# A change to a kernel

A Trainium2 kernel in raw Bass. Each change is traced through the code before it is run; then its result is given, and at the end why.

## The inputs

From the reference program:

~~~python
kernel_name = 'mk_cond_resid_d2_seqx_r4_60f772'
~~~

The reference program's inputs, by name, type and shape:

~~~text
x: float32 [4, 512, 512]
cond_2048: float32 [4, 512]
L0_cond_W_emb: float32 [512, 1024]
L0_cond_b_emb: float32 [1024]
L0_cond_g_norm: float32 [512]
L0_cond_W_qkv: float32 [512, 1536]
L0_cond_g_q: float32 [32]
L0_cond_g_k: float32 [32]
L0_cond_W_out: float32 [512, 512]
L1_cond_W_ih: float32 [512, 1536]
L1_cond_W_hh: float32 [512, 1536]
L1_cond_b_ih: float32 [1536]
L1_cond_b_hh: float32 [1536]
~~~

## The kernel

This version passes the check below. Parts that the changes do not touch are left out, as marked.

~~~python
from contextlib import ExitStack
import concourse.bass as bass
from concourse import mybir
ALU = mybir.AluOpType
ACT = mybir.ActivationFunctionType
F32 = mybir.dt.float32
F32R = mybir.dt.float32r
AX_X = mybir.AxisListType.X
P = 128
B, T, D = 4, 512, 512
HEADS = 16
DH = D // HEADS
KT = D // P
TT = T // P
G = HEADS // 4
EPS = 1e-6
BLK = P // B
QD = 32
N_TILES = G * TT
N_QUADS = G * TT
LAG = 6
ALL_TILES = B * N_TILES
ALL_QUADS = B * N_QUADS
N_SLOTS = ALL_QUADS + LAG + 1
N_BLK = T // BLK
RING = 36
HIST = 16
ENTRY = 3 * 17
GCOL = 3 * P
LEAD = 12
WAVE = 8
FETCH_LEAD = 17
ADD = 8
def attention_gru_kernel(nc, x, cond, W_emb, b_emb, g_norm, W_qkv, g_q, g_k, W_out,
                         W_ih, W_hh, b_ih, b_hh, out):
    with ExitStack() as ctx:
        def sb(name, shape):
            return ctx.enter_context(nc.sbuf_tensor(name, shape, F32))
        def sem(name):
            return ctx.enter_context(nc.semaphore(name))
# ... lines 41 to 43 left out
        wout = sb("wout", [P, KT, D])
# ... lines 45 to 52 left out
        b_hid = sb("b_hid", [P, GCOL])
        x1T = sb("x1T", [P, KT, B, T])
        wemb = x1T[:].rearrange("p k b t -> p (k b t)")[:, 0:KT * 2 * D].rearrange("p (k n) -> p k n", k=KT)
        xb = sb("xb", [P, TT, D])
        xT = sb("xT", [P, 2, KT, T])
# ... lines 58 to 62 left out
        qk_ms = sb("qk_ms", [P, 2, 8])
        qk_rs = sb("qk_rs", [P, 2, 8])
        qn = sb("qn", [P, 2, 2 * P])
        norm_qk = sb("norm_qk", [P, 2, 2 * P])
        negmax = sb("negmax", [P, 2, 4])
        sums = sb("sums", [P, 2, 4])
# ... lines 69 to 76 stand in the diff
        hist_flat = xb_flat[:, D:D + HIST * ENTRY]
        gate_cols = lambda ap, g, j: ap.rearrange("p (g c j x) -> p g c j x", c=KT, j=4, x=QD)[:, g, :, j, :]
        rT = sb("rT", [P, P])
        znT = sb("znT", [P, 2, P])
        r_pair = sb("r_pair", [P, 16, 2])
        z_trip = sb("z_trip", [P, 16, 3])
        with ExitStack() as attention_only:
            xnT = attention_only.enter_context(nc.sbuf_tensor("xnT", [P, 2, KT, T], F32))
            xr = attention_only.enter_context(nc.sbuf_tensor("xr", [P, TT, D], F32))
# ... lines 86 to 88 left out
            probs = attention_only.enter_context(nc.sbuf_tensor("probs", [P, 4, T], F32))
            probsT = attention_only.enter_context(nc.sbuf_tensor("probsT", [P, 4, TT, P], F32))
            embT = sq[:, 0, :]
        seeds = sb("seeds", [P, RING, GCOL])
        gi_spill = nc.dram_tensor("gi_spill", (2, B, P, GCOL), F32, kind="Internal").ap()
        ps = ctx.enter_context(nc.psum_tensor("ps", [P, 8, 512], F32))
# ... lines 95 to 101 stand in the diff
        def piece_of(slot):
            b, u = divmod(slot, N_TILES)
            if not 0 <= slot < ALL_TILES:
# ... lines 105 to 127 stand in the diff
            "ssq_done", "rstd_done", "xr_ready", "xn_ps", "xnT_dve", "xnT_act", "x_ps",
            "xT_ready", "out_sent", "pool_waited",
            "proj_done", "sq_done", "ss_done", "recip_done", "half_ready", "norm_done", "ms_done", "qkms_done", "qkrs_done", "qn_done", "tqk_done", "qkT_ready",
            "s_done", "max_done", "exp_done", "pt_done", "ptev_dve", "ptev_act",
            "rexp_done", "rtr_done", "r_ready", "pv_done", "oT_ready", "ox_ready", "y_done", "x1_ready",
# ... lines 133 to 139 stand in the diff
        def arguments(step, half):
            return ps[:, step_banks(step)[1 + half], 2 * P:2 * P + 16]
        def seed_parts(block_no, wave):
            first = (block_no * BLK + wave * WAVE) % RING
            count = min(WAVE, RING - first)
            done = wave * WAVE
# ... lines 146 to 155 left out
        def elements(step, half):
            first = step % HIST * ENTRY + 3 + 24 * half
            return hist_flat[:, first:first + 24]
        def next_elements(step, half):
            first = (step + 1) % HIST * ENTRY + 3 + 24 * half - 1
            return hist_flat[:, first:first + 24]
        def fetch(queue, n, wave, j):
            for first, done, count in seed_parts(n, wave):
                rows = slice(QD * j + done, QD * j + done + count)
                queue.dma_start(seeds[QD * j:QD * j + B, first:first + count, 0:2 * P],
                                gi_spill[n % 2, :, rows, 0:2 * P]).then_inc(ld_gi[wave], 16)
                queue.dma_start(seeds[QD * j + B:QD * j + 2 * B, first:first + count, 2 * P:3 * P],
                                gi_spill[n % 2, :, rows, 2 * P:3 * P]).then_inc(ld_gi[wave], 16)
        block = ctx.enter_context(nc.Block())
        @block.sync
        def _(sp):
# ... lines 172 to 184 left out
            for j in range(4):
                quarter = slice(QD * j, QD * j + QD)
                for tile, source in ((b_in, b_ih), (b_hid, b_hh)):
                    sp.dma_start(tile[quarter, :].rearrange("p (n x) -> p n x", x=QD),
                                 source.rearrange("(n j x) -> j n x", j=4, x=QD)[j].partition_broadcast(QD)
                                 ).then_inc(ld_bias, 16)
            for b in range(B):
                sp.wait_ge(s["xT_ready"], (b * KT + KT))
                sp.wait_ge(s["xr_ready"], b * TT + TT)
                if b < B - 1:
                    sp.dma_start(xb[:], x[b + 1].rearrange("(t p) f -> p t f", p=P)).then_inc(ld_x, 16)
            def spill(n, b):
                sp.wait_ge(s["gi_evac"], B * n + b + 1)
                if n >= 2 and b == 0:
                    for wave in range(4):
                        sp.wait_ge(ld_gi[wave], gi_landed(n - 2, wave))
                sp.dma_start(gi_spill[n % 2, b], gi_image[:, b, :]).then_inc(st_gi, 16)
# ... lines 202 to 222 stand in the diff
                    if due == 0:
                        sp.wait_ge(st_gi, 16 * B * (n + 1))
                    sp.wait_ge(s["seeded"], step + 2)
                    fetch(sp, n, wave, j)
# ... lines 227 to 230 left out
            sp.wait_ge(s["rows_ready"], KT * N_BLK)
            sp.dma_start(out[:, T - BLK:T, :], out_rows).then_inc(st_out, 16)
            sp.wait_ge(st_out, 16 * B * (N_BLK - 1) + 16)
        @block.gpsimd
        def _(pool):
            def await_on_pool(semaphore, value):
                pool.wait_ge(semaphore, value)
                pool.sem_inc(s["pool_waited"], 1)
# ... lines 239 to 243 left out
            def rms_of_rows(batch):
                await_on_pool(s["ssq_done"], (batch + 1))
                nc.gpsimd.tensor_scalar(ms[:], ssq[:], D * EPS, None, ALU.add).then_inc(s["ms_done"], 1)
                await_on_pool(s["ms_done"], (batch + 1))
# ... lines 248 to 257 stand in the diff
                if 0 <= n < ALL_TILES:
                    await_on_pool(s["ss_done"], n + 1)
                    nc.gpsimd.tensor_scalar(qk_ms[:, n % 2], qk_ss[:, n % 2], DH * EPS, None, ALU.add).then_inc(s["qkms_done"], 1)
                    await_on_pool(s["qkms_done"], n + 1)
                    nc.gpsimd.tensor_tensor(qk_rs[:, n % 2], qk_ms[:, n % 2], half_neg[:], ALU.pow).then_inc(s["qkrs_done"], 1)
                    await_on_pool(s["qkrs_done"], n + 1)
                    nc.gpsimd.tensor_tensor(norm_qk[:, n % 2].rearrange("p (a h d) -> p a h d", a=2, d=DH),
                                            g_row[:].unsqueeze(2).broadcast_to([P, 2, 4, DH]),
                                            qk_rs[:, n % 2, :].rearrange("p (a h) -> p a h", a=2).unsqueeze(3).broadcast_to([P, 2, 4, DH]),
                                            ALU.mult).then_inc(s["norm_done"], 1)
                    if n % N_TILES == 8 and n // N_TILES < B - 1:
                        rms_of_rows(n // N_TILES + 1)
                if 0 <= done < LAST_GROUP and done % TT == TT - 1:
# ... lines 271 to 290 stand in the diff
                return nc.tensor.transpose(dst, src, ident[:])
            pe.wait_ge(ld_cond, 16 * 3)
            pe.wait_ge(s["ident_ready"], 1)
            rows = N_COND + N_BEMB + N_GN
            nc.tensor.transpose(ps[:, VECTORS_BANK, 0:rows], vectors[0:rows, :], ident[0:rows, 0:rows]).then_inc(s["vectors_ps"], 1)
            pe.wait_ge(ld_x, 16)
            pe.wait_ge(ld_x_first, 16)
            for c in range(KT):
                for t in range(TT):
                    last = transpose(ps[:, X_BANKS[c], P * t:P * t + P], xb[:, t, P * c:P * c + P])
                last.then_inc(s["x_ps"], 1)
            pe.wait_ge(s["cond_ready"], 1)
            pe.wait_ge(s["bank_zero"], 1)
            for k in range(KT):
                pe.wait_ge(ld_emb[k], 16)
                for j in range(4):
                    last = nc.tensor.matmul(ps[QD * j:QD * j + B, EMB_BANK, 0:2 * P], condT[:, k, :],
# ... lines 308 to 310 left out
            for c in range(KT):
                if SC[c] == EMB_BANK:
                    pe.wait_ge(s["embT_done"], 1)
                for t in range(TT):
                    if c == 0:
                        pe.wait_ge(s["xr_ready"], t + 1)
                    last = transpose(ps[:, SC[c], P * t:P * t + P], xr[:, t, P * c:P * c + P])
                last.then_inc(s["xn_ps"], 1)
            pe.wait_ge(ld_wqkv_first, 48)
            def await_piece(slot):
                piece = piece_of(slot)
                if piece is not None:
                    kind, b, c = piece
                    if kind == "x":
# ... lines 325 to 332 stand in the diff
                        pe.wait_ge(s["xnT_act"], 2 * b + c // 2 + 1)
            def transpose_qk(i):
                if i == 0:
                    pe.wait_ge(s["xT_ready"], KT)
                else:
                    pe.wait_ge(s["qkT_ready"], i)
                await_piece(i + 1)
                pe.wait_ge(s["qn_done"], i + 1)
                for a in range(2):
                    last = transpose(ps[:, PM, P * a:P * a + P], qn[:, i % 2, P * a:P * a + P])
# ... lines 343 to 354 stand in the diff
                first, width = (0, 2 * P) if gates == GATES_RZ else (2 * P, P)
                for j in range(4):
                    last = nc.tensor.matmul(ps[QD * j:QD * j + QD, bank, first:first + width],
                                            x1T[:, k, b, BLK * block_no:BLK * block_no + BLK],
# ... lines 359 to 361 left out
            def gi_piece(n, b, i, bank):
                for k, gates in PIECES[i]:
                    last = gi_part(k, gates, b, n, bank)
                if i == 5:
                    last.then_inc(s["gi_done"], 1)
            def last_slots(slot, parts):
                if slot in (GI0_SLOT, GI0_SLOT + 1, GI0_SLOT + 2, Y0_SLOT + 1):
                    b = B - 1 if slot > Y0_SLOT else slot - GI0_SLOT
# ... lines 370 to 376 stand in the diff
                        gi_piece(0, b, i, PM)
                elif slot == Y0_SLOT:
                    if 0 in parts:
# ... lines 380 to 390 stand in the diff
                if kind == "x":
                    for t in range(TT):
                        last = transpose(ps[:, PM, P * t:P * t + P], xb[:, t, P * c:P * c + P])
                    last.then_inc(s["x_ps"], 1)
                elif kind == "xn":
                    pe.wait_ge(s["xr_ready"], b * TT + TT)
# ... lines 397 to 408 stand in the diff
                    out_projection(b, c, PM)
            for slot in range(N_SLOTS):
                n, i, m = slot, slot - 2, slot - LAG
                def transpose_rexp():
                    pe.wait_ge(s["rexp_done"], m)
                    transpose(ps[:, PJ[slot % 2], 3 * P:4 * P], rexp[:]).then_inc(s["rtr_done"], 1)
                def project(k):
                    b, tile = divmod(n, N_TILES)
                    g, t = divmod(tile, TT)
# ... lines 418 to 424 stand in the diff
                    if q == 0:
                        pe.wait_ge(s["qkT_ready"], TT * g + TT)
                    for hh in range(4):
                        if m == 0:
                            pass
                        elif hh < 2:
                            pe.wait_ge(s["ptev_dve"], 2 * m - 1 + hh)
                        else:
                            pe.wait_ge(s["ptev_act"], 2 * m - 3 + hh)
# ... lines 434 to 443 stand in the diff
                        pe.wait_ge(s["oT_ready"], g + 1)
                    elif m - 1 > LAST_GROUP:
                        pe.wait_ge(s["oq_ready"], q)
                    pe.wait_ge(s["ptev_dve"], 2 * m)
                    pe.wait_ge(s["ptev_act"], 2 * m)
                    for kc in range(TT):
                        for hh in range(4):
                            last = nc.tensor.matmul(
                                ps[QD * hh:QD * hh + QD, PO, P * q:P * q + P],
# ... lines 453 to 459 stand in the diff
                    if n % N_TILES == 0:
                        pe.wait_ge(s["xnT_dve"], 2 * (n // N_TILES) + 2)
                        pe.wait_ge(s["xnT_act"], 2 * (n // N_TILES) + 2)
# ... lines 463 to 469 left out
                for hh in range(4):
                    if 0 <= m < ALL_QUADS:
                        pe.wait_ge(s["exp_done"], 4 * m + hh + 1)
# ... lines 473 to 482 stand in the diff
                if slot < LAG and 0 <= i:
                    transpose_qk(i)
                if piece_of(slot) is not None:
                    run_piece(slot)
            pe.wait_ge(ld_whh, 16)
            def hidden_side(bank, gates, chunks, step, half):
                for k in (2 * half, 2 * half + 1):
                    first = step % HIST * ENTRY + 3 * (1 + B * k) + 1
                    for j in range(4):
                        weights = whh[:, k, :].rearrange("p (g c j x) -> p g c j x", c=KT, j=4, x=QD)[:, gates, chunks, j, :]
                        last = nc.tensor.matmul(ps[QD * j:QD * j + B, bank, 0:P],
# ... lines 494 to 496 left out
            R_GATE, ZN_GATES = 0, slice(1, 3)
            ALL_CHUNKS, CHUNKS_A, CHUNKS_B = slice(0, 4), slice(0, 2), slice(2, 4)
            def open_banks(banks):
                for bank in banks:
                    for j in range(4):
# ... lines 502 to 513 stand in the diff
                                            x1T[:, c, b, BLK * m:BLK * m + BLK], ident[:], start=True, stop=True,
                                            tile_position=(0, BLK * b))
                return last
            for step in range(T):
                m, u = divmod(step, BLK)
                r_bank, zna_bank, znb_bank = step_banks(step)
                pe.wait_ge(s["h_a"], step + 1)
                pe.wait_ge(s["seeded"], step + 1)
# ... lines 522 to 528 left out
                if step in gi_steps:
                    n, b, i = gi_steps[step]
                    if i == 0:
# ... lines 532 to 551 stand in the diff
                        if m + 1 == N_BLK:
                            pe.wait_ge(s["rows_ready"], KT * (m - 1))
                        else:
                            pe.wait_ge(s["gi_evac"], B * (m + 2))
                    rows_of_block(m - 1, u - 15).then_inc(s["rows_ps"], 1)
            pe.wait_ge(s["out_added"], T // ADD)
# ... lines 558 to 561 left out
        def _(act):
            act.dma_start(vectors[0:N_COND, :], cond.rearrange("b (k p) -> (b k) p", p=P)).then_inc(ld_cond, 16)
            act.dma_start(vectors[N_COND:N_COND + N_BEMB, :], b_emb.rearrange("(c p) -> c p", p=P)).then_inc(ld_cond, 16)
            act.dma_start(vectors[N_COND + N_BEMB:N_COND + N_BEMB + N_GN, :], g_norm.rearrange("(c p) -> c p", p=P)).then_inc(ld_cond, 16)
            act.dma_start(g_row[:, 0, :], g_q.partition_broadcast(P)).then_inc(ld_g, 16)
            act.dma_start(g_row[:, 1, :], g_k.partition_broadcast(P)).then_inc(ld_g, 16)
            def sum_squares(part):
                for t in part:
                    last = nc.scalar.activation(xr[:, t, :], xb[:, t, :], ACT.Square, accum_out=ssq[:, t:t + 1])
# ... lines 571 to 593 left out
            for slot in range(N_SLOTS):
# ... lines 595 to 605 left out
                if piece is not None:
                    kind, b, c = piece
# ... lines 608 to 611 left out
                def evacuate_qk(i):
                    g, t = divmod(i, TT)
                    act.wait_ge(s["tqk_done"], i + 1)
                    nc.scalar.activation(qkT[:, g % 2, :, P * t:P * t + P],
                                         ps[:, PM, 0:2 * P].rearrange("p (a t) -> p a t", a=2),
                                         ACT.Copy).then_inc(s["qkT_ready"], 1)
                if 3 <= slot <= LAG:
                    evacuate_qk(slot - 3)
                if 0 <= m - 1 < ALL_QUADS:
                    g, q = divmod(m - 1, TT)
# ... lines 622 to 631 stand in the diff
                                             accum_out=sums[:, m % 2, hh:hh + 1]).then_inc(s["exp_done"], 1)
                    for hh in (2, 3):
                        act.wait_ge(s["pt_done"], 4 * m + hh + 1)
                        nc.scalar.activation(probsT[:, hh, :, :].rearrange("p k q -> p (k q)"), ps[:, SC[hh], :],
                                             ACT.Copy).then_inc(s["ptev_act"], 1)
                b, u = divmod(slot, N_TILES)
                if b < B - 1 and u in (7, 8):
                    act.wait_ge(ld_x, 16 * (b + 2))
                    sum_squares((0, 1) if u == 7 else (2, 3))
            def seed(step):
                r_bank, zna_bank, znb_bank = step_banks(step)
                nc.scalar.activation(ps[:, r_bank, 0:P], seeds[:, step % RING, 0:P], ACT.Copy)
                nc.scalar.activation(ps[:, zna_bank:znb_bank + 1, 0:P].rearrange("p h (g n) -> p h g n", g=2),
                                     seeds[:, step % RING, P:3 * P].rearrange("p (g h n) -> p h g n", g=2, h=2),
                                     ACT.Copy).then_inc(s["seeded"], 1)
            def copy_rows(c):
# ... lines 648 to 654 stand in the diff
            act.wait_ge(s["pairs_ready"], 1)
            act.wait_ge(ld_gi[0], gi_landed(0, 0))
            seed(0)
            seed(1)
            for step in range(T):
# ... lines 660 to 673 left out
                if step + 2 < T:
                    if (step + 2) % WAVE == 0:
                        wave = (step + 2) // WAVE % 4
# ... lines 677 to 689 left out
        def _(dve):
            dve.sem_inc(s["oT_ready"], 1)
# ... lines 692 to 707 left out
            nc.vector.tensor_tensor(mod_all[:].rearrange("p b c -> p c b"), embT.rearrange("p (c x) -> p c x", x=QD)[:, :, 0:B],
                                    bembT[:].unsqueeze(2).broadcast_to([P, 2 * KT, B]), ALU.add).then_inc(s["mod_sum"], 1)
            dve.wait_ge(s["mod_sum"], 1)
            nc.vector.tensor_tensor(mod_all[:, :, 0:KT], mod_all[:, :, 0:KT], gnT[:].unsqueeze(1).broadcast_to([P, B, KT]),
                                    ALU.mult).then_inc(s["mod_ready"], 1)
            dve.wait_ge(s["mod_ready"], 1)
            def scaled_rows(b, c, bank):
                dve.wait_ge(s["xn_ps"], b * KT + c + 1)
                nc.vector.tensor_scalar(xnT[:, b % 2, c, :], ps[:, bank, :], mod_all[:, b, c:c + 1],
                                        mod_all[:, b, KT + c:KT + c + 1], ALU.mult, ALU.add).then_inc(s["xnT_dve"], 1)
            def residual(b, c, bank):
# ... lines 719 to 738 stand in the diff
                if n > 0 and b == 0:
                    dve.wait_ge(st_gi, 16 * B * n)
                nc.vector.tensor_tensor(gi_image[:, b, :], ps[:, bank, 0:GCOL], b_in[:],
                                        ALU.add).then_inc(s["gi_evac"], 1)
            def prepare_recurrence():
# ... lines 744 to 749 stand in the diff
                dve.wait_ge(s["hid_n_ready"], 1)
                nc.vector.tensor_copy(hist[:, 0, 1:17, 1], condT[:].rearrange("p k b -> p (k b)"))
                nc.vector.memset(z_trip[:, :, 1], -1.0).then_inc(s["pairs_ready"], 1)
            for c in (0, 2):
                scaled_rows(0, c, SC[c])
            def over_qk_rms(j):
# ... lines 756 to 758 left out
                nc.vector.tensor_tensor(qn[:, j % 2, :], ps[:, pj(j), 0:2 * P], norm_qk[:, j % 2, :], ALU.mult).then_inc(s["qn_done"], 1)
            for slot in range(N_SLOTS):
# ... lines 761 to 768 left out
                if piece is not None:
                    kind, b, c = piece
                    if kind == "xn" and c % 2 == 0:
# ... lines 772 to 785 stand in the diff
                        nc.vector.reduce_max(negmax[:, m % 2, hh:hh + 1], ps[:, SC[hh], :], AX_X,
                                             negate=True).then_inc(s["max_done"], 1)
                    if m > LAST_GROUP:
                        normalize_last(m - 1 - LAST_GROUP)
                    if slot == Y0_SLOT + 1:
                        evacuate_gi(0, B - 1, PM)
                    for hh in (0, 1):
                        dve.wait_ge(s["pt_done"], 4 * m + hh + 1)
                        nc.vector.tensor_copy(probsT[:, hh, :, :].rearrange("p k q -> p (k q)"),
                                              ps[:, SC[hh], :]).then_inc(s["ptev_dve"], 1)
                    dve.wait_ge(s["exp_done"], 4 * m + 4)
# ... lines 797 to 799 left out
                if 0 <= m < ALL_QUADS:
# ... lines 801 to 803 left out
                    nc.vector.tensor_copy(rexp[:].rearrange("p (h d) -> p h d", d=DH),
                                          recip[:].unsqueeze(2).broadcast_to([P, 4, DH])).then_inc(s["rexp_done"], 1)
                if 0 <= m - 1 < LAST_GROUP and (m - 1) % TT == TT - 1:
# ... lines 807 to 834 stand in the diff
                x1_part = x1T[:].rearrange("p c b t -> p (c b) t")[:, :, first:first + ADD]
                if entries + ADD <= HIST:
# ... lines 837 to 839 left out
                for lo, hi, entry in pieces:
                    h_part = hist[:, entry:entry + hi - lo, 1:17, 1].rearrange("p t e -> p e t")
                    last = nc.vector.tensor_tensor(x1_part[:, :, lo:hi], x1_part[:, :, lo:hi], h_part, ALU.add)
                last.then_inc(s["out_added"], 1)
            for step in range(T):
# ... lines 845 to 849 left out
                def candidate(half):
                    first = 16 * half
# ... lines 852 to 874 left out
                dve.wait_ge(s["zb_done"], step + 1)
                new_state(1).then_inc(s["h_b"], 1)
# ... lines 877 to 884 stand in the diff
                    add_out(step - 1 - ADD)
            dve.wait_ge(s["h_a"], T + 1)
            dve.wait_ge(s["h_b"], T + 1)
            add_out(T - ADD)
# ... lines 889 to 905 left out
~~~

## The check

Each version is built for the chip and then run in the instruction-level simulator with its race detector on. The run must end, and the outputs must be finite and agree with the reference within bounds. A version can fail by a data race, a semaphore race, a deadlock, NaN or inf, wrong values, a read of memory that it has not written, or a refusal by the build. The simulator fills memory that was never written with NaN and refuses most reads of bytes that still belong to an earlier tile.

## Change 1, to the kernel above

~~~diff
--- before.py
+++ after.py
@@ -69,8 +69,9 @@
         recip = sb("recip", [P, 4])
         rexp = sb("rexp", [P, P])
         rT_sb = sb("rT_sb", [P, 2, T])
-        oT = sb("oT", [P, 2, G, T])
+        oT = sb("oT", [P, G, T])
         gi_image = sb("gi_image", [P, B, GCOL])
+        blank = sb("blank", [P, GCOL])
         xb_flat = xb[:].rearrange("p a b -> p (a b)")
         out_rows = xb_flat[:, 0:D]
         hist = xb_flat[:, D:D + HIST * ENTRY].rearrange("p (t e s) -> p t e s", e=17, s=3)
@@ -95,7 +96,6 @@
         SC, PO, PJ, PM = (0, 1, 2, 3), 4, (5, 6), 7
         pj = lambda n: SC[n] if n < 4 else PJ[n % 2]
         X_SLOT, Y_SLOT, XN_SLOT = 2, 7, 11
-        LATE = (2, 3)
         LAST_GROUP = ALL_QUADS - TT
         GI0_SLOT, Y0_SLOT = ALL_TILES + 1, LAST_GROUP + LAG + 2
         EARLY_RING = 2 * WAVE
@@ -105,23 +105,18 @@
                 return None
             if b >= 1 and X_SLOT <= u < X_SLOT + KT:
                 return "x", b, u - X_SLOT
-            if b >= 1 and b - 1 not in LATE and Y_SLOT <= u < Y_SLOT + KT:
+            if b >= 1 and Y_SLOT <= u < Y_SLOT + KT:
                 return "y", b - 1, u - Y_SLOT
-            if b - 1 in LATE and u == Y_SLOT:
-                return "y0", b - 1, 0
             if b < B - 1 and XN_SLOT <= u < XN_SLOT + KT:
                 return "xn", b + 1, u - XN_SLOT
             return None
-        FULL_Y = KT * (B - len(LATE))
-        LATE_Y = {1: (1, 2), 2: (1, 3), 4: (2, 2), 5: (2, 3), 8: (3, 2), 9: (3, 3)}
-        late_index = {m: i for i, m in enumerate(LATE_Y)}
-        Y_STEP = 12
+        FULL_Y = KT * (B - 1)
         X_BANKS = (PO, PJ[0], PJ[1], PM)
         EMB_BANK, VECTORS_BANK = SC[3], SC[2]
         N_COND, N_BEMB, N_GN = B * KT, 2 * KT, KT
         GI_BANKS, ROW_BANK = (6, 7), 7
-        (ld_cond, ld_emb0, ld_emb1, ld_emb2, ld_emb3, ld_wqkv_first, ld_wqkv_rest, ld_x_first, ld_wout, ld_wih, ld_whh, ld_bias, ld_gi0, ld_gi1, ld_gi2, ld_gi3, ld_x, ld_g, st_gi, st_out) = (
-            sem(n) for n in ("ld_cond", "ld_emb0", "ld_emb1", "ld_emb2", "ld_emb3", "ld_wqkv_first", "ld_wqkv_rest", "ld_x_first", "ld_wout", "ld_wih", "ld_whh", "ld_bias", "ld_gi0", "ld_gi1", "ld_gi2", "ld_gi3",
+        (ld_cond, ld_emb0, ld_emb1, ld_emb2, ld_emb3, ld_wqkv_first, ld_wqkv_rest, ld_x_first, ld_blank, ld_blank_rest, ld_wout, ld_wih, ld_whh, ld_bias, ld_gi0, ld_gi1, ld_gi2, ld_gi3, ld_x, ld_g, st_gi, st_out) = (
+            sem(n) for n in ("ld_cond", "ld_emb0", "ld_emb1", "ld_emb2", "ld_emb3", "ld_wqkv_first", "ld_wqkv_rest", "ld_x_first", "ld_blank", "ld_blank_rest", "ld_wout", "ld_wih", "ld_whh", "ld_bias", "ld_gi0", "ld_gi1", "ld_gi2", "ld_gi3",
                              "ld_x", "ld_g", "st_gi", "st_out"))
         s = {n: sem(n) for n in (
             "ident_zero", "ident_ready", "vectors_ps", "cond_ready", "emb_done", "bank_zero", "embT_done", "mod_sum", "mod_ready", "gk_ready",
@@ -133,7 +128,7 @@
             "bias_ready", "hid_n_ready", "pairs_ready", "banks_open", "gi_done", "gi_evac", "seeded", "h_a", "h_b",
             "r_sum", "zna_sum", "znb_sum", "rT_ready", "znaT_ready", "znbT_ready", "r_ready_gru", "va_done", "vb_done",
             "za_done", "zb_done", "na_done", "nb_done", "out_added", "rows_ps", "rows_ready",
-            "oq_ready", "ox_last", "y_late", "x1_late", "seeds_early", "seeds_rest")}
+            "oq_ready", "ox_last", "blank_ready")}
         def step_banks(step):
             first = 3 * (step % 2)
             return first, first + 1, first + 2
@@ -202,21 +197,32 @@
             def send_rows(m, b):
                 sp.wait_ge(s["rows_ready"], KT * (m + 1))
                 sp.dma_start(out[b, m * BLK:m * BLK + BLK, :], out_rows[BLK * b:BLK * b + BLK, :]).then_inc(st_out, 16)
+            def fill(first, end, landed):
+                sp.dma_start(seeds[:, first:end, :], blank[:].unsqueeze(1).broadcast_to([P, end - first, GCOL])).then_inc(landed, 16)
+            sp.wait_ge(s["blank_ready"], 1)
+            sp.wait_ge(s["proj_done"], ALL_TILES)
+            fill(0, EARLY_RING, ld_blank)
             for b in range(B):
                 spill(0, b)
             sp.wait_ge(st_gi, 16 * B)
-            sp.wait_ge(s["seeds_early"], 1)
+            sp.wait_ge(ld_blank, 16)
             for j in (0, 1):
                 fetch(sp, 0, 0, j)
             for j in range(4):
                 fetch(sp, 0, 1, j)
             spill(1, 0)
-            sp.wait_ge(s["seeds_rest"], 1)
-            for wave in (2, 3):
-                for j in range(4):
-                    fetch(sp, 0, wave, j)
+            sp.wait_ge(s["pv_done"], ALL_QUADS)
+            sp.wait_ge(s["ptev_act"], 2 * ALL_QUADS)
+            sp.wait_ge(s["exp_done"], 4 * ALL_QUADS)
             for step in range(T):
                 m, u = divmod(step, BLK)
+                if step in (1, 2, 3, 4, 5):
+                    sp.wait_ge(s["seeded"], step + 2)
+                    fill(EARLY_RING + 4 * (step - 1), EARLY_RING + 4 * step, ld_blank_rest)
+                if 7 <= step < 15:
+                    if step == 7:
+                        sp.wait_ge(ld_blank_rest, 16 * 5)
+                    fetch(sp, 0, 2 + (step - 7) // 4, (step - 7) % 4)
                 if step in fetch_steps:
                     n, due = fetch_steps[step]
                     wave, j = divmod(due, 4)
@@ -248,10 +254,6 @@
                 nc.gpsimd.tensor_tensor(rstd[:], ms[:], half_neg[:, 0:TT], ALU.pow).then_inc(s["rstd_done"], 1)
             await_on_pool(s["half_ready"], 1)
             rms_of_rows(0)
-            def clear_seeds(first, end):
-                nc.gpsimd.memset(seeds[:, first:end, 0:2 * P], 0.0)
-                return nc.gpsimd.tensor_copy(seeds[:, first:end, 2 * P:3 * P],
-                                             b_hid[:, 2 * P:3 * P].unsqueeze(1).broadcast_to([P, end - first, P]))
             await_on_pool(s["gk_ready"], 1)
             for slot in range(N_SLOTS + 1):
                 n, done = slot - 1, slot - LAG - 2
@@ -271,20 +273,16 @@
                     b, g = divmod(done // TT, G)
                     await_on_pool(s["oT_ready"], b * G + g + 2)
                     await_on_pool(s["xT_ready"], b * KT + KT)
-                    nc.gpsimd.tensor_tensor(xT[:, b % 2, g, :], xT[:, b % 2, g, :], oT[:, b % 2, g, :], ALU.add).then_inc(s["ox_ready"], 1)
+                    nc.gpsimd.tensor_tensor(xT[:, b % 2, g, :], xT[:, b % 2, g, :], oT[:, g, :], ALU.add).then_inc(s["ox_ready"], 1)
                 if done >= LAST_GROUP:
                     q = done - LAST_GROUP
                     tokens = slice(P * q, P * q + P)
                     await_on_pool(s["oq_ready"], q + 1)
-                    nc.gpsimd.tensor_tensor(xT[:, 1, G - 1, tokens], xT[:, 1, G - 1, tokens], oT[:, 1, G - 1, tokens],
+                    nc.gpsimd.tensor_tensor(xT[:, 1, G - 1, tokens], xT[:, 1, G - 1, tokens], oT[:, G - 1, tokens],
                                             ALU.add).then_inc(s["ox_last"], 1)
                 if slot == ALL_TILES + 1:
                     await_on_pool(s["proj_done"], ALL_TILES)
                     pool.dma_start(whh[:], W_hh.rearrange("(k p) n -> p k n", p=P)).then_inc(ld_whh, 16)
-                    await_on_pool(ld_bias, 16 * 8)
-                    clear_seeds(0, EARLY_RING).then_inc(s["seeds_early"], 1)
-            await_on_pool(s["pv_done"], ALL_QUADS)
-            clear_seeds(EARLY_RING, RING).then_inc(s["seeds_rest"], 1)
         @block.tensor
         def _(pe):
             def transpose(dst, src):
@@ -325,8 +323,6 @@
                         pe.wait_ge(s["xT_ready"], b * KT + c + 1)
                     elif kind == "y":
                         pe.wait_ge(s["x1_ready"], b * KT + c + 1)
-                    elif kind == "y0":
-                        pe.wait_ge(s["x1_ready"], FULL_Y + 1)
                     elif c % 2 == 0:
                         pe.wait_ge(s["xnT_dve"], 2 * b + c // 2 + 1)
                     else:
@@ -343,12 +339,12 @@
                 last.then_inc(s["tqk_done"], 1)
             def out_projection(b, c, bank):
                 for k in range(KT):
-                    last = nc.tensor.matmul(ps[:, bank, :], wout[:, k, P * c:P * c + P], oT[:, b % 2, k, :],
+                    last = nc.tensor.matmul(ps[:, bank, :], wout[:, k, P * c:P * c + P], oT[:, k, :],
                                             start=(k == 0), stop=(k == KT - 1))
                 last.then_inc(s["y_done"], 1)
             def quarter_projection(b, q, c, k, bank):
                 return nc.tensor.matmul(ps[:, bank, P * c:P * c + P], wout[:, k, P * c:P * c + P],
-                                        oT[:, b % 2, k, P * q:P * q + P], start=(k == 0), stop=(k == KT - 1))
+                                        oT[:, k, P * q:P * q + P], start=(k == 0), stop=(k == KT - 1))
             GATES_RZ, GATE_N = slice(0, 2), 2
             PIECES = [[(k, GATES_RZ)] for k in range(KT)] + [[(0, GATE_N), (1, GATE_N)], [(2, GATE_N), (3, GATE_N)]]
             def gi_part(k, gates, b, block_no, bank):
@@ -370,7 +366,7 @@
                     if 0 in parts:
                         pe.wait_ge(ld_wih, 16)
                         pe.wait_ge(s["qkT_ready"], ALL_TILES)
-                        pe.wait_ge(s["x1_ready"], FULL_Y + 1 + (b == B - 1))
+                        pe.wait_ge(s["x1_ready"], FULL_Y + (b == B - 1))
                         if b > 0:
                             pe.wait_ge(s["gi_evac"], b)
                     for i in parts:
@@ -380,11 +376,17 @@
                         pe.wait_ge(ld_wout, 16)
                         pe.wait_ge(s["oq_ready"], 1)
                         pe.wait_ge(s["gi_evac"], B - 1)
-                    for c in [p for p in parts if p < KT]:
+                    for c in [p // 2 if p < 3 else p - 1 for p in parts if p not in (1, 5)]:
                         for k in range(KT):
                             last = quarter_projection(B - 1, 0, c, k, PM)
                         if c == KT - 1:
                             last.then_inc(s["y_done"], 1)
+            def last_quarter(q, bank):
+                pe.wait_ge(s["oq_ready"], q + 1)
+                for c in range(KT):
+                    for k in range(KT):
+                        last = quarter_projection(B - 1, q, c, k, bank)
+                last.then_inc(s["y_done"], 1)
             def run_piece(slot):
                 kind, b, c = piece_of(slot)
                 pe.wait_ge(s["qkT_ready"], slot - 1)
@@ -397,12 +399,6 @@
                     for t in range(TT):
                         last = transpose(ps[:, PM, P * t:P * t + P], xr[:, t, P * c:P * c + P])
                     last.then_inc(s["xn_ps"], 1)
-                elif kind == "y0":
-                    pe.wait_ge(s["oT_ready"], b * G + G + 1)
-                    for c in range(KT):
-                        for k in range(KT):
-                            last = quarter_projection(b, 0, c, k, PM)
-                    last.then_inc(s["y_done"], 1)
                 else:
                     pe.wait_ge(ld_wout, 16)
                     pe.wait_ge(s["oT_ready"], b * G + G + 1)
@@ -418,7 +414,7 @@
                     return nc.tensor.matmul(ps[:, pj(n), 0:3 * P], xnT[:, b % 2, k, P * t:P * t + P],
                                             wqkv[:, k, :].rearrange("p (a g n) -> p a g n", a=3, g=G)[:, :, g, :],
                                             start=(k == 0), stop=(k == KT - 1))
-                if 0 <= m - 1 and (i < ALL_TILES or m == ALL_QUADS):
+                if 0 <= m - 1 and (i < ALL_TILES - 2 or m == ALL_QUADS):
                     transpose_rexp()
                 if 0 <= m < ALL_QUADS:
                     g, q = divmod(m, TT)
@@ -434,10 +430,8 @@
                         head = slice(DH * hh, DH * hh + DH)
                         nc.tensor.matmul(ps[:, SC[hh], :], qkT[head, g % 2, 0, P * q:P * q + P], qkT[head, g % 2, 1, :],
                                          start=True, stop=True, tile_position=(DH * hh, 0)).then_inc(s["s_done"], 1)
-                        if hh == 0 and i >= ALL_TILES:
-                            transpose_rexp()
-                if slot >= LAG and i < ALL_TILES:
-                    transpose_qk(i)
+                if i >= ALL_TILES - 2 and m < ALL_QUADS:
+                    transpose_rexp()
                 if 0 <= m - 1 < ALL_QUADS:
                     g, q = divmod(m - 1, TT)
                     if q == 0:
@@ -453,7 +447,11 @@
                                 v_sb[:, g % G, kc, QD * hh:QD * hh + QD], probsT[:, hh, kc, :],
                                 start=(kc == 0), stop=(kc == TT - 1), tile_position=(0, QD * hh))
                     last.then_inc(s["pv_done"], 1)
-                last_slots(slot, range(6) if slot == Y0_SLOT + 1 else (0,))
+                if slot >= LAG and i < ALL_TILES:
+                    transpose_qk(i)
+                last_slots(slot, (0, 1))
+                if slot == Y0_SLOT + 1:
+                    last_slots(slot, range(2, 6))
                 if n < ALL_TILES:
                     if n == TT:
                         pe.wait_ge(ld_wqkv_rest, 48)
@@ -473,10 +471,18 @@
                         for kc in range(TT):
                             last = transpose(ps[:, SC[hh], P * kc:P * kc + P], probs[:, hh, P * kc:P * kc + P])
                         last.then_inc(s["pt_done"], 1)
-                    if n < ALL_TILES and hh == 1:
+                    if n < ALL_TILES and hh == 0:
                         project(1)
-                    if slot != Y0_SLOT + 1:
-                        last_slots(slot, ((1,), (2,), (3,), (4, 5))[hh])
+                    if slot != Y0_SLOT + 1 and hh == 1:
+                        last_slots(slot, (2,))
+                    if slot != Y0_SLOT + 1 and hh == 3:
+                        last_slots(slot, (3, 4, 5))
+                if slot == Y0_SLOT + 1:
+                    pe.wait_ge(s["gi_evac"], B)
+                    last_quarter(1, PM)
+                if slot == Y0_SLOT + 2:
+                    last_quarter(2, SC[2])
+                    last_quarter(3, SC[3])
                 if n < ALL_TILES:
                     project(2)
                     project(3).then_inc(s["proj_done"], 1)
@@ -502,12 +508,13 @@
                         last = nc.tensor.matmul(ps[QD * j:QD * j + B, bank, 0:P], ident[:, 0:B], ident[:],
                                                 start=True, stop=True, tile_position=(0, QD * j))
                 return last
-            open_banks(SC)
             pe.wait_ge(s["r_ready"], ALL_QUADS)
+            pe.wait_ge(s["x1_ready"], FULL_Y + 3)
+            open_banks((0, 1, 2, 4, 5))
             for i in range(6):
                 gi_piece(1, 0, i, GI_BANKS[0])
-            pe.wait_ge(s["oq_ready"], TT)
-            open_banks((PO, PJ[0])).then_inc(s["banks_open"], 1)
+            pe.wait_ge(s["x1_ready"], FULL_Y + 4)
+            open_banks((3,)).then_inc(s["banks_open"], 1)
             def rows_of_block(m, c):
                 for b in range(B):
                     last = nc.tensor.matmul(ps[BLK * b:BLK * b + BLK, ROW_BANK, P * c:P * c + P],
@@ -532,20 +539,7 @@
                         pe.wait_ge(s["gi_evac"], B * n + b - 1)
                         if b == 1 and n >= 3:
                             pe.wait_ge(s["rows_ready"], KT * (n - 2))
-                        if b == 0 and n - 2 in LATE_Y:
-                            pe.wait_ge(s["x1_late"], late_index[n - 2] + 1)
-                        if b == LATE[0] and n >= TT and n % TT == 0:
-                            pe.wait_ge(s["x1_late"], len(LATE) * (n // TT))
                     gi_piece(n, b, i, GI_BANKS[b % 2])
-                if m in LATE_Y and Y_STEP <= u < Y_STEP + 8:
-                    q, b = LATE_Y[m]
-                    c, half = divmod(u - Y_STEP, 2)
-                    if u == Y_STEP:
-                        pe.wait_ge(s["gi_evac"], B * (m + 1) + 3)
-                    for k in (2 * half, 2 * half + 1):
-                        last = quarter_projection(b, q, c, k, GI_BANKS[0])
-                    if u == Y_STEP + 7:
-                        last.then_inc(s["y_late"], 1)
                 if m > 0 and 15 <= u < 15 + KT:
                     if u == 15:
                         pe.wait_ge(s["out_added"], BLK // ADD * m)
@@ -622,10 +616,10 @@
                     act.wait_ge(s["rtr_done"], m)
                     nc.scalar.activation(rT_sb[:, g % 2, P * q:P * q + P], ps[:, PJ[slot % 2], 3 * P:4 * P],
                                          ACT.Copy).then_inc(s["r_ready"], 1)
-                if slot >= LAG and i < ALL_TILES:
-                    evacuate_qk(i)
                 if 0 <= m < ALL_QUADS:
                     for hh in range(4):
+                        if hh == 1 and i < ALL_TILES:
+                            evacuate_qk(i)
                         act.wait_ge(s["max_done"], 4 * m + hh + 1)
                         nc.scalar.activation(probs[:, hh, :], ps[:, SC[hh], :], ACT.Exp,
                                              bias=negmax[:, m % 2, hh:hh + 1],
@@ -648,7 +642,7 @@
                 nc.scalar.activation(out_rows[:, P * c:P * c + P], ps[:, ROW_BANK, P * c:P * c + P],
                                      ACT.Copy).then_inc(s["rows_ready"], 1)
             act.wait_ge(st_gi, 16 * B)
-            act.wait_ge(s["seeds_early"], 1)
+            act.wait_ge(ld_blank, 16)
             for j in (2, 3):
                 fetch(act, 0, 0, j)
             act.wait_ge(s["banks_open"], 1)
@@ -719,20 +713,18 @@
                 dve.wait_ge(s["ox_ready"], b * KT + c + 1)
                 dve.wait_ge(s["y_done"], b * KT + c + 1)
                 nc.vector.tensor_tensor(x1T[:, c, b, :], ps[:, bank, :], xT[:, b % 2, c, :], ALU.add).then_inc(s["x1_ready"], 1)
-            def first_quarter(b, bank):
-                if b == B - 1:
-                    dve.wait_ge(s["ox_last"], 1)
-                    dve.wait_ge(s["ox_ready"], KT * B - 1)
-                else:
-                    dve.wait_ge(s["ox_ready"], KT * b + KT)
-                dve.wait_ge(s["y_done"], FULL_Y + 1 + b - LATE[0])
-                nc.vector.tensor_tensor(x1T[:, :, b, 0:P], ps[:, bank, :].rearrange("p (c t) -> p c t", t=P),
-                                        xT[:, b % 2, :, 0:P], ALU.add).then_inc(s["x1_ready"], 1)
+            def quarter_residual(q, bank):
+                tokens = slice(P * q, P * q + P)
+                dve.wait_ge(s["ox_last"], q + 1)
+                dve.wait_ge(s["ox_ready"], KT * B - 1)
+                dve.wait_ge(s["y_done"], FULL_Y + q + 1)
+                nc.vector.tensor_tensor(x1T[:, :, B - 1, tokens], ps[:, bank, :].rearrange("p (c t) -> p c t", t=P),
+                                        xT[:, 1, :, tokens], ALU.add).then_inc(s["x1_ready"], 1)
             def normalize_last(q):
                 tokens = slice(P * q, P * q + P)
                 dve.wait_ge(s["pv_done"], LAST_GROUP + q + 1)
                 dve.wait_ge(s["r_ready"], LAST_GROUP + q + 1)
-                nc.vector.tensor_tensor(oT[:, 1, G - 1, tokens], ps[:, PO, tokens], rT_sb[:, 1, tokens],
+                nc.vector.tensor_tensor(oT[:, G - 1, tokens], ps[:, PO, tokens], rT_sb[:, 1, tokens],
                                         ALU.mult).then_inc(s["oq_ready"], 1)
             def evacuate_gi(n, b, bank):
                 dve.wait_ge(s["gi_done"], B * n + b + 1)
@@ -744,6 +736,8 @@
                 dve.wait_ge(ld_bias, 16 * 8)
                 dve.wait_ge(s["xT_ready"], B * KT)
                 nc.vector.tensor_tensor(b_in[:, 0:2 * P], b_in[:, 0:2 * P], b_hid[:, 0:2 * P], ALU.add).then_inc(s["bias_ready"], 1)
+                nc.vector.memset(blank[:, 0:2 * P], 0.0)
+                nc.vector.tensor_copy(blank[:, 2 * P:3 * P], b_hid[:, 2 * P:3 * P]).then_inc(s["blank_ready"], 1)
                 nc.vector.memset(r_pair[:], 0.0)
                 nc.vector.memset(z_trip[:, :, 0], 0.0)
                 nc.vector.memset(hist_flat, 0.0).then_inc(s["hid_n_ready"], 1)
@@ -772,14 +766,12 @@
                         scaled_rows(b, c, PM)
                     elif kind == "y":
                         residual(b, c, PM)
-                    elif kind == "y0":
-                        first_quarter(b, PM)
                 if slot == GI0_SLOT + 1:
                     dve.wait_ge(s["bias_ready"], 1)
                 if GI0_SLOT < slot <= GI0_SLOT + 3:
                     evacuate_gi(0, slot - GI0_SLOT - 1, PM)
                 elif slot == Y0_SLOT + 1:
-                    first_quarter(B - 1, PM)
+                    quarter_residual(0, PM)
                 if 0 <= m < ALL_QUADS:
                     for hh in range(4):
                         dve.wait_ge(s["s_done"], 4 * m + hh + 1)
@@ -807,28 +799,23 @@
                     b, g = divmod((m - 1) // TT, G)
                     dve.wait_ge(s["pv_done"], m)
                     dve.wait_ge(s["r_ready"], m)
-                    if b > 1:
-                        dve.wait_ge(s["ox_ready"], (b - 1) * KT)
-                        dve.wait_ge(s["y_done"], (b - 1) * KT)
-                    nc.vector.tensor_tensor(oT[:, b % 2, g, :], ps[:, PO, :], rT_sb[:, g % 2, :], ALU.mult).then_inc(s["oT_ready"], 1)
+                    if b > 0:
+                        dve.wait_ge(s["ox_ready"], b * KT)
+                        dve.wait_ge(s["y_done"], b * KT)
+                    nc.vector.tensor_tensor(oT[:, g, :], ps[:, PO, :], rT_sb[:, g % 2, :], ALU.mult).then_inc(s["oT_ready"], 1)
                 b, u = divmod(slot, N_TILES)
                 if b < B - 1 and u in (9, 10):
                     over_rms(b + 1, (0, 1) if u == 9 else (2, 3))
                 if slot == ALL_TILES - 2:
                     prepare_recurrence()
             normalize_last(TT - 1)
+            quarter_residual(1, PM)
             dve.wait_ge(s["pairs_ready"], 1)
             dve.sem_inc(s["h_a"], 1)
             dve.sem_inc(s["h_b"], 1)
+            quarter_residual(2, SC[2])
+            quarter_residual(3, SC[3])
             evacuate_gi(1, 0, GI_BANKS[0])
-            def late_quarter(m):
-                q, b = LATE_Y[m]
-                tokens = slice(P * q, P * q + P)
-                dve.wait_ge(s["y_late"], late_index[m] + 1)
-                dve.wait_ge(s["ox_ready"], KT * B - 1)
-                dve.wait_ge(s["ox_last"], TT)
-                nc.vector.tensor_tensor(x1T[:, :, b, tokens], ps[:, GI_BANKS[0], :].rearrange("p (c t) -> p c t", t=P),
-                                        xT[:, b % 2, :, tokens], ALU.add).then_inc(s["x1_late"], 1)
             def add_out(first):
                 at = first % HIST
                 entries = (at + 1) % HIST
@@ -877,8 +864,6 @@
                 if step in evac_steps:
                     n, b = evac_steps[step]
                     evacuate_gi(n, b, GI_BANKS[b % 2])
-                if m in LATE_Y and u == Y_STEP + 7:
-                    late_quarter(m)
                 if step % ADD == 1 and step > ADD:
                     dve.wait_ge(s["h_a"], step)
                     dve.wait_ge(s["h_b"], step)
~~~

### Trace

1. Hunks, in order.
- `oT` becomes `[P, G, T]`; new SBUF tile `blank`.
- `LATE`, `"y0"`, `LATE_Y` go; `FULL_Y` = 12; every b ≥ 1 runs four `"y"` pieces.
- Semaphores: `ld_blank`, `ld_blank_rest`, `blank_ready` in; `y_late`, `x1_late`, `seeds_early`, `seeds_rest` out.
- SP: `fill` copies `blank` into `seeds`; waves 2 and 3 of block 0 move into steps 7 to 14.
- Pool: `clear_seeds` goes, with its waits on `ld_bias` and `pv_done`.
- PE: `x1_ready` counts, `parts` mapping, `last_quarter` (PM, `SC[2]`, `SC[3]`), `transpose_rexp` and `transpose_qk` moved, `project(1)` at `hh == 0`, `open_banks` regrouped.
- ACT: `evacuate_qk(i)` moves to `hh == 1`.
- DVE: `quarter_residual`, writes of `blank`, waits on `oT`.

2. Constants. `ALL_TILES` = `ALL_QUADS` = 64, `N_SLOTS` = 71, `LAST_GROUP` = 60, `GI0_SLOT` = 65, `Y0_SLOT` = 68, `EARLY_RING` = 16. m = slot − 6, i = slot − 2.

3. Space. `oT` loses 8192 bytes a partition, `blank` adds 1536: the total shrinks.

4. Single `oT`. DVE writes `oT[:, 0, :]` of batch b when m − 1 = 16b + 3, slot 16b + 10. It needs `y_done` ≥ 4b. The y pieces of batch b − 1 run at slots 16b + 7 to 16b + 10, so the fourth comes at the end of PE's slot 16b + 10. Does PE need this DVE write earlier in that slot? The P·V of that slot has q = 3 and precedes; `oT_ready` for the next group is waited in slot 16b + 11. No cycle. `ox_ready` ≥ 4b covers Pool's reads. `normalize_last` follows these waits in DVE's stream.

5. Does `transpose_qk`, now after P·V, and `evacuate_qk` at `hh == 1` deadlock? ACT needs `tqk_done` i + 1 after exp 0; PE issues `transpose_qk(i)` before its `exp_done` waits. `run_piece` waits `qkT_ready` ≥ slot − 1 = i + 1, met in the same slot. Scores at q = 0 need `qkT_ready` ≥ m + 4, and from m = 4 on slot − 1 delivered (m + 3) + 1. At slot 6, i = 4, count 5, after slots 3 to 6 evacuated 0 to 3. Counts are continuous.

6. `transpose_rexp` coverage. The first form runs for slots 7 to 63 and 70, the second for 64 to 69. Each slot has exactly one. At 64 and 65 it writes `PJ[slot % 2]` columns 384:512 after the scores, later than before. The P·V follows and increments `pv_done`.

7. PM at slot 65, the last `transpose_qk` (i = 63). It writes PM and increments `tqk_done` 64. `last_slots(65, (0, 1))` then waits `qkT_ready` ≥ 64, which ACT gives after exp 0 of m = 59. That needs `max_done`, which DVE gives from `s_done`, already issued. Closed by `pe.wait_ge(s["qkT_ready"], ALL_TILES)`.

8. Tail counts. `y_done`: 12, then 13 at slot 68. There `parts` (0, 1) gives c = 0, (2,) gives c = 1, (3, 4, 5) gives c = 2, 3. All four appear once. `quarter_residual(0)` waits 13 and raises `x1_ready` to 13, as the b = 3 `gi` at slot 69 requires. `last_quarter(1, PM)` waits `gi_evac` ≥ 4 and `oq_ready` ≥ 2; q = 1 is normalized by DVE at m = 62, slot 68. Count 14.

9. Banks 2 and 3 at slot 70. `last_quarter(2, SC[2])` and `last_quarter(3, SC[3])` overwrite banks that ACT last reads at `ptev_act` 127 and 128. The P·V for m = 64 precedes them and waits `ptev_act` ≥ 2·64 = 128. `oq_ready` 3 comes at DVE slot 69, and 4 from `normalize_last(TT - 1)` after `pv_done` 64. Pool's `ox_last` q comes at done = 60 + q, up to its slot 71. Closed.

10. `open_banks((0, 1, 2, 4, 5))` waits `x1_ready` ≥ 15, the read of bank 2. Bank 4's last read is `oq_ready` 4, waited in `last_quarter(3)`. Bank 5 is covered by `r_ready` 64, banks 0, 1 by `ptev_dve` 128. Bank 6 for `gi_piece(1, 0)` was last read at `r_ready` 64 (slot 70, `PJ[0]`). Bank 3 waits 16. Meanwhile DVE reads bank 3 while PE writes other banks only.

11. `blank`. DVE memsets columns 0:256 and copies 256:384 from `b_hid`, after `ld_bias` ≥ 128. Only the copy increments `blank_ready`. The Trainium skill, PSUM page, calls the VectorE queue strict FIFO; the passing code uses the same pattern for `r_pair` before `hid_n_ready`, but the order rests on that FIFO statement. The broadcast is on the DMA source, which is allowed.

12. `seeds` is allocated after `attention_only` closes, so it overlays `xnT`, `xr`, the tiles of lines 86 to 88, `probs`, `probsT`. A row is 1536 bytes. `fill(0, 16)` writes bytes 0 to 24575; `xnT` takes 16384, `xr` 8192, together 24576. PE's reads of `xnT` end at `proj_done` 64, which SP waits. `xr` was last read by the xn pieces of slot 46 or earlier, ahead of that matmul. Closed.

13. Later fills cover rows 16 to 35 after `pv_done` 64, `ptev_act` 128, `exp_done` 256. PE's reads of `probs` precede the last P·V. `qkT` reads do too, and those of `v_sb` end with it. Five fills on `ld_blank_rest` are waited only at the full 80. Fetches of waves 2 and 3 follow that wait.

14. Does SP feed ACT in time? `seeded` ≥ step + 2 for steps 1 to 5 needs rows up to 6, wave 0. ACT needs wave 2 at seed 16 and wave 3 at seed 24. SP's steps 7 to 14 may also hold `fetch_steps` waits of `seeded` ≥ 16 at most, seeds 0 to 15, waves 0 and 1. No cycle from these. Rows 32 to 35, first used by block 1, are filled by step 5; `fetch_steps` and SP lines 227 to 230 are left out, so the first fetch into them is not printed. A block-1 fetch falls after the wait at step 7.

15. `ld_gi` counts. Wave 2 and 3 fetches of block 0 issue the same increments. A block-1 fetch on the same wave comes later in SP's order, after `seeded` waits.

16. Removed `x1_late` waits. All of `x1T` is written by `x1_ready` 16, which PE waits before the step loop. `add_out` runs on DVE after the residuals.

17. Remaining same-bank question at slot 68: DVE reads PO tokens for q while PE writes PO; PE waits `oq_ready` ≥ q before each P·V. `xT[:, b % 2]` for batch 2 residuals at slots 56 to 59 precedes no rewrite, since no batch 4 exists.

18. Forecast. No count or bank fault is found in the printed lines. The riskiest new access is `fill(0, EARLY_RING, ld_blank)` over `xnT` and `xr` while attention still runs, closed by `sp.wait_ge(s["proj_done"], ALL_TILES)` and the exact 24576-byte fit. Residual risk is a race in the reordered PE and ACT schedule through unprinted lines. The version is expected to pass.

Verdict before the run: it passes the check (chance of passing: 66 in 100).

### Result

The version passed the check.

## Why change 1 passed

A near version read memory that it had not written, or went out of bounds:

~~~text
RuntimeError: Attempt to read data for sbuf tensor seeds (id: 48) accessed memory that's potentially conflicting with
  - xnT (line 84, 
~~~

From that version to this one (the hunks that bear on the fault; 5 others are left out):

~~~diff
--- before.py
+++ after.py
@@ -70,6 +70,7 @@
         rexp = sb("rexp", [P, P])
         rT_sb = sb("rT_sb", [P, 2, T])
-        oT = sb("oT", [P, 2, G, T])
+        oT = sb("oT", [P, G, T])
         gi_image = sb("gi_image", [P, B, GCOL])
+        blank = sb("blank", [P, GCOL])
         xb_flat = xb[:].rearrange("p a b -> p (a b)")
         out_rows = xb_flat[:, 0:D]
@@ -197,8 +198,13 @@
                 sp.wait_ge(s["rows_ready"], KT * (m + 1))
                 sp.dma_start(out[b, m * BLK:m * BLK + BLK, :], out_rows[BLK * b:BLK * b + BLK, :]).then_inc(st_out, 16)
+            def fill(first, end, landed):
+                sp.dma_start(seeds[:, first:end, :], blank[:].unsqueeze(1).broadcast_to([P, end - first, GCOL])).then_inc(landed, 16)
+            sp.wait_ge(s["blank_ready"], 1)
+            sp.wait_ge(s["proj_done"], ALL_TILES)
+            fill(0, EARLY_RING, ld_blank)
             for b in range(B):
                 spill(0, b)
             sp.wait_ge(st_gi, 16 * B)
-            sp.wait_ge(s["seeds_early"], 1)
+            sp.wait_ge(ld_blank, 16)
             for j in (0, 1):
                 fetch(sp, 0, 0, j)
@@ -206,10 +212,16 @@
                 fetch(sp, 0, 1, j)
             spill(1, 0)
-            sp.wait_ge(s["seeds_rest"], 1)
-            for wave in (2, 3):
-                for j in range(4):
-                    fetch(sp, 0, wave, j)
+            sp.wait_ge(s["pv_done"], ALL_QUADS)
+            sp.wait_ge(s["ptev_act"], 2 * ALL_QUADS)
+            sp.wait_ge(s["exp_done"], 4 * ALL_QUADS)
             for step in range(T):
                 m, u = divmod(step, BLK)
+                if step in (1, 2, 3, 4, 5):
+                    sp.wait_ge(s["seeded"], step + 2)
+                    fill(EARLY_RING + 4 * (step - 1), EARLY_RING + 4 * step, ld_blank_rest)
+                if 7 <= step < 15:
+                    if step == 7:
+                        sp.wait_ge(ld_blank_rest, 16 * 5)
+                    fetch(sp, 0, 2 + (step - 7) // 4, (step - 7) % 4)
                 if step in fetch_steps:
                     n, due = fetch_steps[step]
@@ -631,5 +643,5 @@
                                      ACT.Copy).then_inc(s["rows_ready"], 1)
             act.wait_ge(st_gi, 16 * B)
-            act.wait_ge(s["seeds_early"], 1)
+            act.wait_ge(ld_blank, 16)
             for j in (2, 3):
                 fetch(act, 0, 0, j)
@@ -709,12 +721,9 @@
                 nc.vector.tensor_tensor(x1T[:, :, B - 1, tokens], ps[:, bank, :].rearrange("p (c t) -> p c t", t=P),
                                         xT[:, 1, :, tokens], ALU.add).then_inc(s["x1_ready"], 1)
-            def fill_hidden_bias(first, end):
-                return nc.vector.tensor_copy(seeds[:, first:end, 2 * P:3 * P],
-                                             b_hid[:, 2 * P:3 * P].unsqueeze(1).broadcast_to([P, end - first, P]))
             def normalize_last(q):
                 tokens = slice(P * q, P * q + P)
                 dve.wait_ge(s["pv_done"], LAST_GROUP + q + 1)
                 dve.wait_ge(s["r_ready"], LAST_GROUP + q + 1)
-                nc.vector.tensor_tensor(oT[:, 1, G - 1, tokens], ps[:, PO, tokens], rT_sb[:, 1, tokens],
+                nc.vector.tensor_tensor(oT[:, G - 1, tokens], ps[:, PO, tokens], rT_sb[:, 1, tokens],
                                         ALU.mult).then_inc(s["oq_ready"], 1)
             def evacuate_gi(n, b, bank):
@@ -728,4 +737,6 @@
                 dve.wait_ge(s["xT_ready"], B * KT)
                 nc.vector.tensor_tensor(b_in[:, 0:2 * P], b_in[:, 0:2 * P], b_hid[:, 0:2 * P], ALU.add).then_inc(s["bias_ready"], 1)
+                nc.vector.memset(blank[:, 0:2 * P], 0.0)
+                nc.vector.tensor_copy(blank[:, 2 * P:3 * P], b_hid[:, 2 * P:3 * P]).then_inc(s["blank_ready"], 1)
                 nc.vector.memset(r_pair[:], 0.0)
                 nc.vector.memset(z_trip[:, :, 0], 0.0)
@@ -798,10 +809,6 @@
                 if slot == ALL_TILES - 2:
                     prepare_recurrence()
-                if slot == GI0_SLOT:
-                    dve.wait_ge(s["proj_done"], ALL_TILES)
-                    fill_hidden_bias(0, EARLY_RING).then_inc(s["seeds_early"], 1)
             normalize_last(TT - 1)
             quarter_residual(1, PM)
-            fill_hidden_bias(EARLY_RING, RING).then_inc(s["seeds_rest"], 1)
             dve.wait_ge(s["pairs_ready"], 1)
             dve.sem_inc(s["h_a"], 1)
~~~

The tightest place is `seeds`. It is allocated after `attention_only` closes, so it takes over the bytes of `xnT`, `xr` and the tiles after them. `seed(step)` reads `seeds[:, step % RING, 0:P]` and `P:3 * P` on all 128 partitions. `fetch` writes columns `0:2 * P` only on partitions `QD * j:QD * j + B`, 16 of the 128.

The deciding rule is the check's own: most reads of bytes that still belong to an earlier tile are refused, those of `seed(step)` among them. Every byte of a row must therefore be written under the name `seeds` before it is read.

In the near version `fill_hidden_bias` copied only columns `2 * P:3 * P`, so in rows 0 to 10 columns 0:256 of the other 112 partitions still belonged to `xnT`. The message names `seeds` against `xnT` but not the instruction. The reader is likely `seed(0)`, since row 0 lies inside the 16384 bytes of `xnT`.

This version closes that gap. `fill` writes `seeds[:, first:end, :]` whole from `blank`, which DVE writes fully with a memset and a copy. Rows 0 to 15 are filled after `proj_done` reaches `ALL_TILES`, and both fetching queues wait on `ld_blank` at 16. Rows 16 to 35 are filled in steps 1 to 5 and awaited by `sp.wait_ge(ld_blank_rest, 16 * 5)`. The original kernel was protected by the memset in `clear_seeds`. Behaviour on the chip: not run.

The trace in hindsight. The forecast was right. Steps 11 to 13 decided it: 16 × 1536 = 24576 = 16384 + 8192 holds. They checked ordering, but never stated that `fetch` leaves columns 0:256 of 112 partitions unwritten, which the near version exposed.

Step 10 is false in "Bank 6 for `gi_piece(1, 0)` was last read at `r_ready` 64 (slot 70, `PJ[0]`)". `PJ` is `(5, 6)`, so `PJ[0]` is bank 5, and that is the bank read at slot 70. Bank 6 is `PJ[1]`, last read for `rT_sb` at slot 69, which is `r_ready` 63. The wait on `r_ready` at 64 covers both banks, so the conclusion stands.

Step 12 holds in "slot 46 or earlier, ahead of that matmul" (32 + 14). It lists PE only, but ACT's printed writes of `xr`, in `sum_squares`, end at slot 40, and PE waits on `xr_ready` before those transposes. The DVE code that works on `xr` is not printed.

Step 14 holds in "`seeded` ≥ 16 at most, seeds 0 to 15": the printed wait is `step + 2`, which is 16 at step 14 whatever the unprinted `fetch_steps` contains. Only its timing of the first block-1 fetch rested on `fetch_steps`. Steps 13 and 15 also leaned on left-out lines. The pass settles those doubts for the simulator only.

To carry over. When a change replaces the code that initializes a tile allocated over freed SBUF, compare the partitions and columns of every read with the union of the writes made under the new name. A partial fill leaves bytes that still belong to the earlier tile.
